# Graph-weighted attention, then adjacency convolution with batch and layer norms

A Trainium2 kernel in Tile, and a series of changes to it. Each change is traced through the code, then its result is given.

`fast_path` walks 16 batches of four-head attention in bursts of two units, where a unit is one batch, head pair, query half and 128-key chunk. `scores` puts both heads' key-by-query products in a two-bank PSUM tile, ScalarE takes `Exp` without a maximum, and `outputs` accumulates `po` on TensorE while VectorE sums `acc`. `normalise` and `residual` finish a group a few bursts later, and the next batch's `values`, `keys` and `graph_mm` steps are slotted between bursts with TensorE held in code order by `manual_schedule`. Later phases aggregate over the normalised adjacency, apply two linear layers with batch norm, and end in a residual and layer norm. Tile supplies the semaphores and slots, and a flag on the range of the softmax denominators sends the whole computation to `general_path` when the unshifted `Exp` is unsafe.

## The inputs

The reference program's inputs, by name, type and shape:

~~~text
x: float32 [16, 1024, 256]
adj: float32 [1024, 1024]
L0_gnn_para: float32 [1, 256, 32, 32]
L0_gnn_kv_w: float32 [256, 512]
L1_gnn_W1: float32 [512, 256]
L1_gnn_b1: float32 [512]
L1_gnn_g1: float32 [512]
L1_gnn_be1: float32 [512]
L1_gnn_W2: float32 [256, 512]
L1_gnn_b2: float32 [256]
L1_gnn_g2: float32 [256]
L1_gnn_be2: float32 [256]
~~~

## The kernel

This version passes the check below. Parts that the changes do not touch are left out, as marked.

~~~python
from contextlib import ExitStack
import numpy as np
import concourse.bass as bass
import concourse.tile as tile
from concourse import mybir
from concourse.masks import make_identity
from concourse._compat import with_exitstack
F32 = mybir.dt.float32
I32 = mybir.dt.int32
AF = mybir.ActivationFunctionType
ALU = mybir.AluOpType
AX = mybir.AxisListType
PSUM = bass.MemoryType.PSUM
DRAM = bass.MemoryType.DRAM
P = 128
HALF = 512
EPS = 1e-5
DEN_LIMIT = 1e25
@with_exitstack
def general_path(
    ctx: ExitStack,
    tc: tile.TileContext,
# ... lines 23 to 35 left out
):
    nc = tc.nc
    B, N, C = x.shape
    H = 4
    D = C // H
    NCH = N // P
    CC = C // P
    FH = W1.shape[0]
    HC = FH // P
    scale = float((1.0 + 1e-06) / (np.sqrt(D) + 1e-06))
    const = ctx.enter_context(tc.tile_pool(name="g_const", bufs=1))
    small = ctx.enter_context(tc.tile_pool(name="g_small", bufs=4))
    dram = ctx.enter_context(tc.tile_pool(name="g_scratch", bufs=1, space=DRAM))
    ps_s = ctx.enter_context(tc.tile_pool(name="g_ps_s", bufs=2, space=PSUM))
    ps_t = ctx.enter_context(tc.tile_pool(name="g_ps_t", bufs=2, space=PSUM))
    ps_o = ctx.enter_context(tc.tile_pool(name="g_ps_o", bufs=2, space=PSUM))
    def tile_s(name):
        return ps_s.tile([P, N], F32, tag="s", name=name)
    def tile_t(name):
        return ps_t.tile([P, HALF], F32, tag="t", name=name)
    def tile_o(name):
        return ps_o.tile([P, D], F32, tag="o", name=name)
    x1_d = [dram.tile([P, NCH, C], F32, tag=f"x1_{b}", name=f"x1_{b}") for b in range(B)]
    h_d = [dram.tile([P, HC, N], F32, tag=f"h_{b}", name=f"h_{b}") for b in range(B)]
    ident = const.tile([P, P], F32, name="ident")
    make_identity(nc, ident)
    mean_w = const.tile([P, P], F32, name="mean_w")
    nc.gpsimd.memset(mean_w, 1.0 / C)
    ones = const.tile([P, 1], F32, name="ones")
    nc.gpsimd.memset(ones, 1.0)
    mhalf = const.tile([P, NCH], F32, name="mhalf")
    nc.gpsimd.memset(mhalf, -0.5)
    def rsqrt(dst, src, eps):
        n = dst.shape[1]
        if eps:
            nc.gpsimd.tensor_scalar(dst, src, eps, None, ALU.add)
            src = dst
        nc.gpsimd.tensor_tensor(dst, src, mhalf[:, :n], ALU.pow)
    def layernorm(t, name):
        st = small.tile([P, NCH, 6], F32, tag="ln_st", name=f"st_{name}")
        mv = small.tile([P, NCH, 2], F32, tag="ln_mv", name=f"mv_{name}")
        rstd = small.tile([P, NCH], F32, tag="ln_rs", name=f"rs_{name}")
        for n in range(NCH):
            nc.vector.bn_stats(st[:, n, :], t[:, n, :])
            nc.vector.bn_aggr(mv[:, n, :], st[:, n, :])
        rsqrt(rstd, mv[:, :, 1], EPS)
        for n in range(NCH):
            nc.vector.tensor_scalar(
                t[:, n, :], t[:, n, :], mv[:, n, 0:1], rstd[:, n : n + 1], ALU.subtract, ALU.mult
            )
    cols = {}
    def load_columns():
        for name, src, k in (
            ("b1", b1, HC), ("g1", g1, HC), ("be1", be1, HC),
            ("b2", b2, CC), ("g2", g2, CC), ("be2", be2, CC),
        ):
            cols[name] = const.tile([P, k], F32, name=f"col_{name}")
            nc.gpsimd.dma_start(cols[name], src.rearrange("(k p) -> p k", p=P))
    w1T = const.tile([P, CC, FH], F32, name="w1T")
    w2T = const.tile([P, HC, C], F32, name="w2T")
    graph = ExitStack()
    adj_pool = graph.enter_context(tc.tile_pool(name="g_adj", bufs=1))
    adj_s = adj_pool.tile([P, NCH, N], F32, name="adj_s")
    with (
        tc.tile_pool(name="g_l0c", bufs=1) as l0c,
        tc.tile_pool(name="g_xp", bufs=3) as xp,
        tc.tile_pool(name="g_xTp", bufs=2) as xTp,
        tc.tile_pool(name="g_crp", bufs=1) as crp,
        tc.tile_pool(name="g_wgp", bufs=NCH) as wgp,
        tc.tile_pool(name="g_qkv", bufs=2) as qkv,
        tc.tile_pool(name="g_pp", bufs=3) as pp,
        tc.tile_pool(name="g_ptp", bufs=3) as ptp,
    ):
        para_s = l0c.tile([P, CC, N], F32, name="para_s")
        kvw_s = l0c.tile([P, CC, 2 * C], F32, name="kvw_s")
        st = {}
        def load_x(b):
            t = xp.tile([P, NCH, C], F32, tag="x", name=f"x_{b}")
            nc.sync.dma_start(t, x[b].rearrange("(n p) c -> p n c", p=P))
            st[b] = {"x": t}
# ... lines 116 to 120 left out
        def prologue(b):
# ... lines 122 to 124 left out
            def step(f, *a):
                steps.append((f, a))
            def begin():
                s["xT"] = xTp.tile([P, CC, N], F32, tag="xT", name=f"xT_{b}")
                csum = small.tile([P, NCH], F32, tag="csum", name=f"csum_{b}")
                nc.vector.tensor_reduce(csum, xt, AX.X, ALU.add)
                s["ncol"] = small.tile([P, NCH], F32, tag="ncol", name=f"ncol_{b}")
                nc.vector.tensor_scalar(s["ncol"], csum, -1.0 / C, None, ALU.mult)
            def transpose_x(c, half):
                pt = tile_t(f"pxT_{b}_{c}_{half}")
                for j in range(4):
                    nc.tensor.transpose(
                        pt[:, j * P : (j + 1) * P], xt[:, 4 * half + j, c * P : (c + 1) * P], ident
                    )
                nc.vector.tensor_copy(s["xT"][:, c, half * HALF : (half + 1) * HALF], pt)
            def row_means():
                ps = tile_s(f"pcr_{b}")
                for half in range(2):
                    hs = slice(half * HALF, (half + 1) * HALF)
                    for c in range(CC):
                        nc.tensor.matmul(
                            ps[:, hs], mean_w, s["xT"][:, c, hs], start=(c == 0), stop=(c == CC - 1)
                        )
                s["crow"] = crp.tile([P, N], F32, tag="crow", name=f"crow_{b}")
                nc.scalar.copy(s["crow"], ps)
            def weights(n):
                w = wgp.tile([P, N], F32, tag="wg", name=f"wg_{b}_{n}")
                nc.scalar.activation(w, s["crow"], AF.Abs, bias=s["ncol"][:, n : n + 1])
                nc.scalar.activation(w, w, AF.Tanh, scale=0.5)
                nc.vector.scalar_tensor_tensor(
                    w, w, 1.0, adj_s[:, n, :], op0=ALU.subtract, op1=ALU.mult
                )
                s["wg", n] = w
            def graph_mm(c, part):
                if part == 0:
                    s["pg"] = tile_s(f"pg_{b}_{c}")
                    if c == 0:
                        s["qT"] = qkv.tile([P, CC, N], F32, tag="qT", name=f"qT_{b}")
# ... lines 163 to 176 left out
            def keys(kc):
                if kc == 0:
                    s["kT"] = qkv.tile([P, CC, N], F32, tag="kT", name=f"kT_{b}")
                ps = tile_s(f"pk_{b}_{kc}")
                for c in range(CC):
                    for half in range(2):
                        hs = slice(half * HALF, (half + 1) * HALF)
                        nc.tensor.matmul(
                            ps[:, hs], kvw_s[:, c, kc * P : (kc + 1) * P], s["xT"][:, c, hs],
                            start=(c == 0), stop=(c == CC - 1),
                        )
                nc.scalar.copy(s["kT"][:, kc, :], ps)
            def values(pair):
                if pair == 0:
                    s["v"] = qkv.tile([P, NCH, C], F32, tag="v", name=f"v_{b}")
# ... lines 192 to 218 left out
        A = {}
        def scores(i):
            b, h, n = units[i]
            r = slice((h % 2) * D, (h % 2) * D + D)
            qT, kT = st[b]["qT"], st[b]["kT"]
            ps = tile_s(f"ps_{i}")
            for half in range(2):
                hs = slice(half * HALF, (half + 1) * HALF)
                nc.tensor.matmul(
                    ps[:, hs], qT[r, h // 2, n * P : (n + 1) * P], kT[r, h // 2, hs],
                    start=True, stop=True,
                )
            nmax = small.tile([P, 1], F32, tag="nmax", name=f"nmax_{i}")
            nc.vector.tensor_reduce(nmax, ps, AX.X, ALU.max, negate=True)
            p = pp.tile([P, N], F32, tag="p", name=f"p_{i}")
            den = small.tile([P, 1], F32, tag="den", name=f"den_{i}")
            nc.scalar.activation(p, ps, AF.Exp, bias=nmax, scale=1.0, accum_out=den)
            rden = small.tile([P, 1], F32, tag="rden", name=f"rden_{i}")
            nc.vector.reciprocal(rden, den)
            A[i] = {"p": p, "rden": rden}
        def transpose_p(i):
            p = A[i]["p"]
            pT = ptp.tile([P, NCH, P], F32, tag="pT", name=f"pT_{i}")
            for half in range(2):
# ... lines 243 to 251 left out
                else:
                    nc.scalar.copy(dst, pt)
            A[i]["pT"] = pT
        def outputs(i):
            b, h, n = units[i]
            s, a = st[b], A.pop(i)
            po = tile_o(f"po_{i}")
            hs = slice(h * D, (h + 1) * D)
            for m in range(NCH):
                nc.tensor.matmul(
                    po, a["pT"][:, m, :], s["v"][:, m, hs], start=(m == 0), stop=(m == NCH - 1)
                )
            xs = s["x"][:, n, hs]
            nc.vector.scalar_tensor_tensor(xs, po, a["rden"], xs, op0=ALU.mult, op1=ALU.add)
            if h == H - 1 and n == NCH - 1:
                layernorm(s["x"], f"l0_{b}")
                nc.gpsimd.dma_start(x1_d[b], s["x"])
                del st[b]
        load_x(1)
# ... lines 271 to 293 left out
    def transpose_weights(src, dst, rows, colsn, pool):
        t = pool.tile([P, rows // P, colsn], F32, name=f"wl_{rows}")
        nc.sync.dma_start(t, src.rearrange("(r p) c -> p r c", p=P))
        for c in range(colsn // P):
            pt = tile_t(f"pw_{rows}_{c}")
            for r in range(rows // P):
                nc.tensor.transpose(pt[:, r * P : (r + 1) * P], t[:, r, c * P : (c + 1) * P], ident)
            nc.vector.tensor_copy(dst[:, c, :], pt[:, :rows])
    bn1_st = const.tile([P, HC, 2 * B, 6], F32, name="bn1_st")
    bn2_st = const.tile([P, CC, 2 * B, 6], F32, name="bn2_st")
    with (
        tc.tile_pool(name="g_wl", bufs=1) as wl,
        tc.tile_pool(name="g_ah", bufs=1) as ah,
        tc.tile_pool(name="g_x1p", bufs=3) as x1p,
        tc.tile_pool(name="g_aggp", bufs=2) as aggp,
        tc.tile_pool(name="g_hp", bufs=2) as hp,
    ):
        transpose_weights(W1, w1T, FH, C, wl)
        transpose_weights(W2, w2T, C, FH, wl)
        rows = ah.tile([P, NCH], F32, name="rows")
        diag = ah.tile([P, NCH], F32, name="diag")
        deg = ah.tile([P, NCH], F32, name="deg")
        dinv = ah.tile([P, NCH], F32, name="dinv")
        scr = ah.tile([P, P], F32, name="scr")
        ahT = ah.tile([P, NCH, N], F32, name="ahT")
        for n in range(NCH):
# ... lines 320 to 323 left out
            )
            nc.vector.tensor_reduce(rows[:, n : n + 1], adj_s[:, n, :], AX.X, ALU.add)
        pcol = tile_o("pcol")
        for m in range(NCH):
            for n in range(NCH):
                nc.tensor.matmul(
                    pcol[:, m : m + 1], adj_s[:, n, m * P : (m + 1) * P], ones,
                    start=(n == 0), stop=(n == NCH - 1),
                )
# ... lines 333 to 337 left out
        for m in range(NCH):
            for half in range(2):
                pt = tile_t(f"pah_{m}_{half}")
                for j in range(4):
                    nc.tensor.transpose(
# ... lines 343 to 348 left out
        def aggregate(b):
            xt = x1p.tile([P, NCH, C], F32, tag="x1", name=f"x1l_{b}")
            nc.sync.dma_start(xt, x1_d[b])
            t = aggp.tile([P, CC, N], F32, tag="agg", name=f"agg_{b}")
            for c in range(CC):
                ps = tile_s(f"pagg_{b}_{c}")
                for m in range(NCH):
                    for half in range(2):
                        hs = slice(half * HALF, (half + 1) * HALF)
                        nc.tensor.matmul(
                            ps[:, hs], xt[:, m, c * P : (c + 1) * P], ahT[:, m, hs],
# ... lines 360 to 363 left out
        def linear1(b):
            t = agg.pop(b)
            ht = hp.tile([P, HC, N], F32, tag="h", name=f"hw_{b}")
            for k in range(HC):
                ps = tile_s(f"ph_{b}_{k}")
                for c in range(CC):
                    for half in range(2):
                        hs = slice(half * HALF, (half + 1) * HALF)
                        nc.tensor.matmul(
                            ps[:, hs], w1T[:, c, k * P : (k + 1) * P], t[:, c, hs],
# ... lines 374 to 376 left out
                for half in range(2):
                    nc.vector.bn_stats(
                        bn1_st[:, k, 2 * b + half, :], ht[:, k, half * HALF : (half + 1) * HALF]
                    )
            nc.gpsimd.dma_start(h_d[b], ht)
        for b in range(B):
            aggregate(b)
# ... lines 384 to 387 left out
    def batchnorm_coeffs(stats, gamma, k, name):
        mv = const.tile([P, k, 2], F32, name=f"{name}_mv")
        sg = const.tile([P, k], F32, name=f"{name}_sg")
        for j in range(k):
            nc.vector.bn_aggr(mv[:, j, :], stats[:, j].rearrange("p a s -> p (a s)"))
        rsqrt(sg, mv[:, :, 1], EPS)
        nc.vector.tensor_mul(sg, sg, gamma)
        return mv, sg
    with tc.tile_pool(name="g_o2p", bufs=1) as o2p:
        o2T = [
            o2p.tile([P, CC, N], F32, tag=f"o2_{b}", name=f"o2_{b}") for b in range(B)
        ]
        with tc.tile_pool(name="g_hl", bufs=3) as hl:
            mv1, sg1 = batchnorm_coeffs(bn1_st, cols["g1"], HC, "bn1")
            for b in range(B):
                ht = hl.tile([P, HC, N], F32, tag="hl", name=f"hl_{b}")
# ... lines 404 to 412 left out
                for c in range(CC):
                    ps = tile_s(f"po2_{b}_{c}")
                    for k in range(HC):
                        for half in range(2):
                            hs = slice(half * HALF, (half + 1) * HALF)
                            nc.tensor.matmul(
                                ps[:, hs], w2T[:, k, c * P : (c + 1) * P], ht[:, k, hs],
# ... lines 420 to 429 left out
        with tc.tile_pool(name="g_fin", bufs=4) as fin:
            mv2, sg2 = batchnorm_coeffs(bn2_st, cols["g2"], CC, "bn2")
            for b in range(B):
                xt = fin.tile([P, NCH, C], F32, tag="xf", name=f"xf_{b}")
# ... lines 434 to 440 left out
                for pair in range(NCH // 2):
                    pt = tile_t(f"pf_{b}_{pair}")
                    for j in range(2):
                        n = 2 * pair + j
                        for c in range(CC):
# ... lines 446 to 448 left out
                            )
                    xs = xt[:, 2 * pair : 2 * pair + 2, :].rearrange("p n c -> p (n c)")
                    nc.vector.tensor_add(xs, pt, xs)
                layernorm(xt, f"l1_{b}")
                nc.gpsimd.dma_start(out[b].rearrange("(n p) c -> p n c", p=P), xt)
@with_exitstack
def fast_path(
# ... lines 456 to 471 left out
):
    nc = tc.nc
    B, N, C = x.shape
    H = 4
    D = C // H
    NCH = N // P
    CC = C // P
    FH = W1.shape[0]
    HC = FH // P
    scale = float((1.0 + 1e-06) / (np.sqrt(D) + 1e-06))
    const = ctx.enter_context(tc.tile_pool(name="const", bufs=1))
    small = ctx.enter_context(tc.tile_pool(name="small", bufs=4))
    dram = ctx.enter_context(tc.tile_pool(name="scratch", bufs=1, space=DRAM))
    ps_s = ctx.enter_context(tc.tile_pool(name="ps_s", bufs=2, space=PSUM))
    ps_t = ctx.enter_context(tc.tile_pool(name="ps_t", bufs=2, space=PSUM))
    ps_o = ctx.enter_context(tc.tile_pool(name="ps_o", bufs=2, space=PSUM))
    def tile_s(name):
        return ps_s.tile([P, N], F32, tag="s", name=name)
    def tile_t(name):
        return ps_t.tile([P, HALF], F32, tag="t", name=name)
    def tile_o(name):
        return ps_o.tile([P, HALF], F32, tag="o", name=name)
    x1_d = [dram.tile([P, NCH, C], F32, tag=f"x1_{b}", name=f"x1_{b}") for b in range(B)]
    c_d = [dram.tile([1, N], F32, tag=f"c_{b}", name=f"c_{b}") for b in range(B)]
    den_d = [dram.tile([2, HALF], F32, tag=f"den_{g}", name=f"den_{g}") for g in range(B * H)]
    h_d = [dram.tile([P, HC, N], F32, tag=f"h_{b}", name=f"h_{b}") for b in range(B)]
    ident = const.tile([P, P], F32, name="ident")
    make_identity(nc, ident)
    ones = const.tile([P, D], F32, name="ones")
    nc.gpsimd.memset(ones, 1.0)
    mhalf = const.tile([P, NCH], F32, name="mhalf")
    nc.gpsimd.memset(mhalf, -0.5)
    def rsqrt(dst, src, eps):
        n = dst.shape[1]
        if eps:
            nc.gpsimd.tensor_scalar(dst, src, eps, None, ALU.add)
            src = dst
        nc.gpsimd.tensor_tensor(dst, src, mhalf[:, :n], ALU.pow)
    def layernorm(t, name):
        st = small.tile([P, NCH, 6], F32, tag="ln_st", name=f"st_{name}")
        mv = small.tile([P, NCH, 2], F32, tag="ln_mv", name=f"mv_{name}")
        rstd = small.tile([P, NCH], F32, tag="ln_rs", name=f"rs_{name}")
        for n in range(NCH):
            nc.vector.bn_stats(st[:, n, :], t[:, n, :])
            nc.vector.bn_aggr(mv[:, n, :], st[:, n, :])
        rsqrt(rstd, mv[:, :, 1], EPS)
        for n in range(NCH):
            nc.vector.tensor_scalar(
                t[:, n, :], t[:, n, :], mv[:, n, 0:1], rstd[:, n : n + 1], ALU.subtract, ALU.mult
            )
    cols = {}
    def load_columns():
        for name, src, k in (
            ("b1", b1, HC), ("g1", g1, HC), ("be1", be1, HC),
            ("b2", b2, CC), ("g2", g2, CC), ("be2", be2, CC),
        ):
            cols[name] = const.tile([P, k], F32, name=f"col_{name}")
            nc.gpsimd.dma_start(cols[name], src.rearrange("(k p) -> p k", p=P))
    graph = ExitStack()
    adj_pool = graph.enter_context(tc.tile_pool(name="adj", bufs=1))
    adj_s = adj_pool.tile([P, NCH, N], F32, name="adj_s")
    with (
        tc.tile_pool(name="l0c", bufs=1) as l0c,
        tc.tile_pool(name="xp", bufs=3) as xp,
        tc.tile_pool(name="xTp", bufs=1) as xTp,
        tc.tile_pool(name="crp", bufs=1) as crp,
        tc.tile_pool(name="wgp", bufs=NCH) as wgp,
        tc.tile_pool(name="qkv", bufs=2) as qkv,
        tc.tile_pool(name="pp", bufs=4) as pp,
        tc.tile_pool(name="accp", bufs=2) as accp,
        tc.tile_pool(name="rdp", bufs=1) as rdp,
        tc.tile_pool(name="op", bufs=2) as op,
    ):
        para_s = l0c.tile([P, CC, N], F32, name="para_s")
        kvw_s = l0c.tile([P, CC, 2 * C], F32, name="kvw_s")
        r_all = l0c.tile([P, B * H, 4, 2], F32, name="r_all")
        st = {}
        def load_x(b):
            t = xp.tile([P, NCH, C], F32, tag="x", name=f"x_{b}")
            nc.sync.dma_start(t, x[b].rearrange("(n p) c -> p n c", p=P))
            st[b] = {"x": t}
# ... lines 553 to 557 left out
        def prologue(b):
            s = st[b]
            xt = s["x"]
            first, steps, side = [], [], []
            def step(f, *a):
                steps.append((f, a))
            def begin():
                s["xT"] = xTp.tile([P, CC, N], F32, tag="xT", name=f"xT_{b}")
                csum = small.tile([P, NCH], F32, tag="csum", name=f"csum_{b}")
                nc.vector.tensor_reduce(csum, xt, AX.X, ALU.add)
                s["ccol"] = small.tile([P, NCH], F32, tag="ccol", name=f"ccol_{b}")
                nc.vector.tensor_scalar(s["ccol"], csum, 1.0 / C, None, ALU.mult)
                ncol = small.tile([P, NCH], F32, tag="ncol", name=f"ncol_{b}")
                nc.vector.tensor_scalar(ncol, csum, -1.0 / C, None, ALU.mult)
                nc.sync.dma_start(c_d[b].rearrange("o (n p) -> p (o n)", p=P), ncol)
                s["crow"] = crp.tile([P, N], F32, tag="crow", name=f"crow_{b}")
                nc.sync.dma_start(s["crow"], c_d[b][0].partition_broadcast(P))
            def transpose_x(c, half):
                if c == 0 and half == 0:
                    begin()
                pt = tile_t(f"pxT_{b}_{c}_{half}")
                for j in range(4):
                    nc.tensor.transpose(
                        pt[:, j * P : (j + 1) * P], xt[:, 4 * half + j, c * P : (c + 1) * P], ident
                    )
                nc.vector.tensor_copy(s["xT"][:, c, half * HALF : (half + 1) * HALF], pt)
            def weights_abs(n):
                w = wgp.tile([P, N], F32, tag="wg", name=f"wg_{b}_{n}")
                nc.scalar.activation(w, s["crow"], AF.Abs, bias=s["ccol"][:, n : n + 1])
                s["wg", n] = w
            def weights_tanh(n):
                w = s["wg", n]
                nc.scalar.activation(w, w, AF.Tanh, scale=0.5)
                nc.vector.scalar_tensor_tensor(
                    w, w, 1.0, adj_s[:, n, :], op0=ALU.subtract, op1=ALU.mult
                )
            def graph_mm(c, half, part):
                if part == 0:
                    s["pg"] = tile_t(f"pg_{b}_{c}_{half}")
                    if c == 0 and half == 0:
                        s["qT"] = qkv.tile([P, CC, N], F32, tag="qT", name=f"qT_{b}")
                ps = s["pg"]
                hs = slice(half * HALF, (half + 1) * HALF)
                for n in (2 * part, 2 * part + 1):
                    nc.tensor.matmul(
# ... lines 603 to 605 left out
                if part == 3:
                    q = s["qT"][:, c, hs]
                    nc.vector.scalar_tensor_tensor(
                        q, ps, -scale, para_s[:, c, hs], op0=ALU.mult, op1=ALU.mult
                    )
                    nc.scalar.activation(q, q, AF.Relu)
            def keys(kc, half):
                if kc == 0 and half == 0:
                    s["kT"] = qkv.tile([P, CC, N], F32, tag="kT", name=f"kT_{b}")
                ps = tile_t(f"pk_{b}_{kc}_{half}")
                hs = slice(half * HALF, (half + 1) * HALF)
                for c in range(CC):
                    nc.tensor.matmul(
                        ps, kvw_s[:, c, kc * P : (kc + 1) * P], s["xT"][:, c, hs],
                        start=(c == 0), stop=(c == CC - 1),
                    )
                nc.scalar.copy(s["kT"][:, kc, hs], ps)
            def values(pair):
                if pair == 0:
                    s["v"] = qkv.tile([P, NCH, C], F32, tag="v", name=f"v_{b}")
                pt = tile_t(f"pv_{b}_{pair}")
                for j in range(2):
                    n = 2 * pair + j
# ... lines 629 to 636 left out
            for c in range(CC):
                for half in range(2):
                    first.append((transpose_x, (c, half)))
            for i in range(4):
                step(values, i)
# ... lines 642 to 646 left out
            for n in range(NCH):
                side.append((weights_abs, (n,)))
                side.append((weights_tanh, (n,)))
            return first, steps, side
        PAIRS = H // 2
        units = [
            (b, pr, qh, m) for b in range(B) for pr in range(PAIRS) for qh in range(2)
            for m in range(NCH)
        ]
        PER = PAIRS * 2 * NCH
        A = {}
        G = {}
        def scores(i):
            b, pr, qh, m = units[i]
            qT, kT = st[b]["qT"], st[b]["kT"]
            ps = tile_s(f"ps_{i}")
            for hd in range(2):
                r = slice(hd * D, (hd + 1) * D)
                nc.tensor.matmul(
                    ps[:, hd * HALF : (hd + 1) * HALF], kT[r, pr, m * P : (m + 1) * P],
                    qT[r, pr, qh * HALF : (qh + 1) * HALF], start=True, stop=True,
                )
            p = pp.tile([P, N], F32, tag="p", name=f"p_{i}")
            nc.scalar.activation(p, ps, AF.Exp)
            A[i] = p
        def outputs(i):
            b, pr, qh, m = units[i]
            s, p = st[b], A.pop(i)
            if m == 0:
                G[b, pr, qh] = {
                    "po": tile_o(f"po_{i}"),
                    "acc": accp.tile([P, N], F32, tag="acc", name=f"acc_{i}"),
                }
            g = G[b, pr, qh]
            for hd in range(2):
                h = 2 * pr + hd
                nc.tensor.matmul(
                    g["po"][hd * D : (hd + 1) * D, :], s["v"][:, m, h * D : (h + 1) * D],
                    p[:, hd * HALF : (hd + 1) * HALF], start=(m == 0), stop=(m == NCH - 1),
                )
            if m == 0:
                g["p0"] = p
            elif m == 1:
                nc.vector.tensor_add(g["acc"], g.pop("p0"), p)
            else:
                nc.vector.tensor_add(g["acc"], g["acc"], p)
        def normalise(b, pr, qh):
            g = G[b, pr, qh]
            k = (b * PAIRS + pr) * 2 + qh
            den = tile_t(f"den_{k}")
            for hd in range(2):
                nc.tensor.matmul(
                    den[hd * D : (hd + 1) * D, :], ones,
                    g["acc"][:, hd * HALF : (hd + 1) * HALF], start=True, stop=True,
                )
            row = rdp.tile([P, HALF], F32, tag="drow", name=f"drow_{k}")
            nc.scalar.copy(row, den)
            for hd in range(2):
                nc.sync.dma_start(den_d[k][hd : hd + 1, :], row[hd * D : hd * D + 1, :])
            col = small.tile([P, 4, 2], F32, tag="dcol", name=f"dcol_{k}")
            for hd in range(2):
                nc.sync.dma_start(
                    col[:, :, hd], den_d[k][hd : hd + 1, :].rearrange("o (n p) -> p (o n)", p=P)
                )
            nc.vector.reciprocal(r_all[:, k], col)
            g["oT"] = op.tile([P, HALF], F32, tag="oT", name=f"oT_{k}")
            nc.scalar.copy(g["oT"], g["po"])
        def residual(b, pr, qh):
            g, s = G.pop((b, pr, qh)), st[b]
            k = (b * PAIRS + pr) * 2 + qh
            pt = tile_t(f"poT_{k}")
            for j in range(4):
                nc.tensor.transpose(
                    pt[:, j * P : (j + 1) * P], g["oT"][:, j * P : (j + 1) * P], ident
                )
            o = rdp.tile([P, 4, 2, D], F32, tag="o", name=f"o_{k}")
            nc.vector.tensor_mul(
                o, pt.rearrange("p (n h d) -> p n h d", h=2, d=D),
                r_all[:, k].unsqueeze(3).to_broadcast([P, 4, 2, D]),
            )
            xs = s["x"][:, 4 * qh : 4 * qh + 4, pr * P : (pr + 1) * P]
            nc.gpsimd.tensor_tensor(xs, xs, o.rearrange("p n h d -> p n (h d)"), ALU.add)
            if pr == PAIRS - 1 and qh == 1:
                layernorm(s["x"], f"l0_{b}")
                nc.gpsimd.dma_start(x1_d[b], s["x"])
                del st[b]
        def run(fs, k):
            for f, a in fs[:k]:
                f(*a)
            del fs[:k]
        BURST = 2
        bursts = [range(i, i + BURST) for i in range(0, len(units), BURST)]
        PERB = PER // BURST
        with tc.manual_schedule(engines={mybir.EngineType.PE}):
            load_x(1)
            first, steps, side = prologue(0)
            run(first, 4)
            while steps:
                run(side, 4)
                run(steps, 2)
            next_first, next_steps, next_side = prologue(1)
            run(next_first, 4)
            full, cols64 = {}, {}
            def back(j):
                run(cols64.get(j, []), 9)
                for i in bursts[j]:
                    outputs(i)
                b, pr, qh, m = units[bursts[j][-1]]
                if m == NCH - 1:
                    cols64.setdefault(j + 1, []).append((normalise, (b, pr, qh)))
                    full.setdefault(j + 5, []).append((residual, (b, pr, qh)))
            for j in range(len(bursts)):
                b, u = j // PERB, j % PERB
                for i in bursts[j]:
                    scores(i)
                if u == 0:
                    steps, side = next_steps, next_side
                    next_first, next_steps, next_side = [], [], []
                run(full.get(j, []), 9)
                if u == 5 and b + 2 < B:
                    load_x(b + 2)
                    next_first, next_steps, next_side = prologue(b + 2)
                run(side, 3)
                run(steps, 1 + u % 2)
                if u >= 10:
                    run(next_first, 1)
                if u == PERB - 1:
                    run(steps, 99)
# ... lines 775 to 778 left out
            for k in range(j, j + 6):
                run(cols64.get(k, []), 9)
                run(full.get(k, []), 9)
        top = l0c.tile([P, 2], F32, name="top")
        nc.vector.tensor_reduce(top[:, 0:1], r_all, AX.XYZ, ALU.max)
        nc.vector.tensor_reduce(top[:, 1:2], r_all, AX.XYZ, ALU.min)
        nc.vector.tensor_scalar(top[:, 0:1], top[:, 0:1], DEN_LIMIT, None, ALU.is_le)
        nc.vector.tensor_scalar(top[:, 1:2], top[:, 1:2], 1.0 / DEN_LIMIT, None, ALU.is_ge)
        pgood = tile_o("pgood")
        nc.tensor.matmul(pgood[0:1, 0:2], ones[:, 0:1], top, start=True, stop=True)
        good = l0c.tile([1, 1], F32, name="good")
        nc.vector.tensor_reduce(good, pgood[0:1, 0:2], AX.X, ALU.add)
        goodi = l0c.tile([1, 1], I32, name="goodi")
        nc.vector.tensor_copy(goodi, good)
        nc.gpsimd.dma_start(good_d, goodi)
    wt = ctx.enter_context(tc.tile_pool(name="wt", bufs=1, side="right"))
    w1T = wt.tile([P, CC, FH], F32, name="w1T")
    w2T = wt.tile([P, HC, C], F32, name="w2T")
    def transpose_weights(src, dst, rows, colsn, pool):
        t = pool.tile([P, rows // P, colsn], F32, name=f"wl_{rows}")
        nc.sync.dma_start(t, src.rearrange("(r p) c -> p r c", p=P))
        for c in range(colsn // P):
            pt = tile_t(f"pw_{rows}_{c}")
            for r in range(rows // P):
                nc.tensor.transpose(pt[:, r * P : (r + 1) * P], t[:, r, c * P : (c + 1) * P], ident)
            nc.vector.tensor_copy(dst[:, c, :], pt[:, :rows])
    bn1_st = const.tile([P, HC, 2 * B, 6], F32, name="bn1_st")
    bn2_st = const.tile([P, CC, 2 * B, 6], F32, name="bn2_st")
    with (
        tc.tile_pool(name="wl", bufs=1) as wl,
        tc.tile_pool(name="ah", bufs=1) as ah,
        tc.tile_pool(name="x1p", bufs=3) as x1p,
        tc.tile_pool(name="aggp", bufs=2) as aggp,
        tc.tile_pool(name="hp", bufs=2) as hp,
    ):
        transpose_weights(W1, w1T, FH, C, wl)
        transpose_weights(W2, w2T, C, FH, wl)
        rows = ah.tile([P, NCH], F32, name="rows")
        diag = ah.tile([P, NCH], F32, name="diag")
        deg = ah.tile([P, NCH], F32, name="deg")
        dinv = ah.tile([P, NCH], F32, name="dinv")
        scr = ah.tile([P, P], F32, name="scr")
        ahT = ah.tile([P, NCH, N], F32, name="ahT")
        for n in range(NCH):
# ... lines 823 to 826 left out
            )
            nc.vector.tensor_reduce(rows[:, n : n + 1], adj_s[:, n, :], AX.X, ALU.add)
        pcol = tile_o("pcol")
        for m in range(NCH):
            for n in range(NCH):
                nc.tensor.matmul(
                    pcol[:, m : m + 1], adj_s[:, n, m * P : (m + 1) * P], ones[:, 0:1],
                    start=(n == 0), stop=(n == NCH - 1),
                )
# ... lines 836 to 840 left out
        for m in range(NCH):
            for half in range(2):
                pt = tile_t(f"pah_{m}_{half}")
                for j in range(4):
                    nc.tensor.transpose(
# ... lines 846 to 851 left out
        def aggregate(b):
            xt = x1p.tile([P, NCH, C], F32, tag="x1", name=f"x1l_{b}")
            nc.sync.dma_start(xt, x1_d[b])
            t = aggp.tile([P, CC, N], F32, tag="agg", name=f"agg_{b}")
            for c in range(CC):
                ps = tile_s(f"pagg_{b}_{c}")
                for m in range(NCH):
                    for half in range(2):
                        hs = slice(half * HALF, (half + 1) * HALF)
                        nc.tensor.matmul(
                            ps[:, hs], xt[:, m, c * P : (c + 1) * P], ahT[:, m, hs],
# ... lines 863 to 866 left out
        def linear1(b):
            t = agg.pop(b)
            ht = hp.tile([P, HC, N], F32, tag="h", name=f"hw_{b}")
            for k in range(HC):
                ps = tile_s(f"ph_{b}_{k}")
                for c in range(CC):
                    for half in range(2):
                        hs = slice(half * HALF, (half + 1) * HALF)
                        nc.tensor.matmul(
                            ps[:, hs], w1T[:, c, k * P : (k + 1) * P], t[:, c, hs],
# ... lines 877 to 879 left out
                for half in range(2):
                    nc.vector.bn_stats(
                        bn1_st[:, k, 2 * b + half, :], ht[:, k, half * HALF : (half + 1) * HALF]
                    )
            nc.gpsimd.dma_start(h_d[b], ht)
        for b in range(B):
            aggregate(b)
# ... lines 887 to 890 left out
    def batchnorm_coeffs(stats, gamma, beta, k, name):
        mv = const.tile([P, k, 2], F32, name=f"{name}_mv")
        sg = const.tile([P, k], F32, name=f"{name}_sg")
        sh = const.tile([P, k], F32, name=f"{name}_sh")
        for j in range(k):
            nc.vector.bn_aggr(mv[:, j, :], stats[:, j].rearrange("p a s -> p (a s)"))
        rsqrt(sg, mv[:, :, 1], EPS)
        nc.vector.tensor_mul(sg, sg, gamma)
        nc.vector.tensor_mul(sh, mv[:, :, 0], sg)
        nc.vector.tensor_sub(sh, beta, sh)
        return sg, sh
    with (
        tc.tile_pool(name="o2p", bufs=1) as o2p,
        tc.tile_pool(name="fin", bufs=3) as fin,
    ):
        o2T = [
            o2p.tile([P, CC, N], F32, tag=f"o2_{b}", name=f"o2_{b}") for b in range(B)
        ]
        xf = {}
        def load_x1(b):
            xf[b] = fin.tile([P, NCH, C], F32, tag="xf", name=f"xf_{b}")
            nc.sync.dma_start(xf[b], x1_d[b])
        with tc.tile_pool(name="hl", bufs=2) as hl:
            sg1, sh1 = batchnorm_coeffs(bn1_st, cols["g1"], cols["be1"], HC, "bn1")
            for b in range(B):
                ht = hl.tile([P, HC, N], F32, tag="hl", name=f"hl_{b}")
# ... lines 917 to 922 left out
                for c in range(CC):
                    ps = tile_s(f"po2_{b}_{c}")
                    for k in range(HC):
                        for half in range(2):
                            hs = slice(half * HALF, (half + 1) * HALF)
                            nc.tensor.matmul(
                                ps[:, hs], w2T[:, k, c * P : (c + 1) * P], ht[:, k, hs],
                                start=(k == 0), stop=(k == HC - 1),
                            )
                    nc.vector.tensor_scalar(
                        o2T[b][:, c, :], ps, cols["b2"][:, c : c + 1], None, ALU.add
                    )
                    for half in range(2):
# ... lines 936 to 942 left out
        def residual2(b):
# ... lines 944 to 949 left out
            st = small.tile([P, NCH, 6], F32, tag="ln_st", name=f"st_l1_{b}")
            mv = small.tile([P, NCH, 2], F32, tag="ln_mv", name=f"mv_l1_{b}")
            for pair in range(NCH // 2):
                pt = tile_t(f"pf_{b}_{pair}")
                for j in range(2):
                    n = 2 * pair + j
                    for c in range(CC):
# ... lines 957 to 959 left out
                        )
                xs = xt[:, 2 * pair : 2 * pair + 2, :].rearrange("p n c -> p (n c)")
                nc.vector.tensor_add(xs, pt, xs)
                for n in (2 * pair, 2 * pair + 1):
                    nc.vector.bn_stats(st[:, n, :], xt[:, n, :])
                    nc.vector.bn_aggr(mv[:, n, :], st[:, n, :])
            rstd = small.tile([P, NCH], F32, tag="ln_rs", name=f"rs_l1_{b}")
            rsqrt(rstd, mv[:, :, 1], EPS)
            nmr = small.tile([P, NCH], F32, tag="ln_nm", name=f"nm_l1_{b}")
# ... lines 969 to 972 left out
        def finish(b, rstd, nmr):
            xt = xf.pop(b)
            for n in range(NCH):
                nc.scalar.activation(
                    xt[:, n, :], xt[:, n, :], AF.Identity,
                    bias=nmr[:, n : n + 1], scale=rstd[:, n : n + 1],
                )
            nc.gpsimd.dma_start(out[b].rearrange("(n p) c -> p n c", p=P), xt)
        before = None
        for b in range(B):
            if b not in xf:
                load_x1(b)
            now = residual2(b)
            if before is not None:
                finish(b - 1, *before)
            before = now
        finish(B - 1, *before)
def kernel_body(tc: tile.TileContext, *args):
    with tc.tile_pool(name="flag", bufs=1, space=DRAM) as flag:
        good_d = flag.tile([1, 1], I32, name="good_d")
        fast_path(tc, *args, good_d)
        good = tc.nc.values_load(good_d[0:1, 0:1], min_val=0, max_val=2 * P)
        with tc.If(good < 2 * P):
            general_path(tc, *args)
_INS = [
# ... lines 998 to 1000 left out
_OUTS = [((16, 1024, 256), "float32")]
def kernel(**inputs):
# ... lines 1003 to 1009 left out
    for name in _INS:
        a = _np.ascontiguousarray(inputs[name])
        arrays[f"in_{name}_dram"] = a
        args.append(nc.dram_tensor(f"in_{name}_dram", a.shape, _mybir.dt.from_np(a.dtype), kind="ExternalInput").ap())
    for i, (shape, dtype) in enumerate(_OUTS):
        dt = _mybir.dt.from_np(_np.dtype(dtype))
        args.append(nc.dram_tensor(f"out_{i}_dram", shape, dt, kind="ExternalOutput").ap())
# ... lines 1017 to 1021 left out
~~~

## The check

Each version is built for the chip and then run in the instruction-level simulator with its race detector on. The run must end, and the outputs must be finite and agree with the reference within bounds. A version can fail by a data race (a PSUM bank conflict among them), a semaphore race, a deadlock, NaN or inf, wrong values, a read of memory that it has not written, or a refusal by the build. The simulator fills memory that was never written with NaN and refuses most reads of bytes that still belong to an earlier tile. Tile gives a tile its slot at its first write; tiles of one tag take their slots in the order in which the code first writes them, while other ready work may be reordered; a deadlock over slots is found when the kernel is built.

## Change 1, to the kernel above

~~~diff
--- before.py
+++ after.py
@@ -660,12 +660,14 @@
             b, pr, qh, m = units[i]
             qT, kT = st[b]["qT"], st[b]["kT"]
             ps = tile_s(f"ps_{i}")
-            for hd in range(2):
-                r = slice(hd * D, (hd + 1) * D)
-                nc.tensor.matmul(
-                    ps[:, hd * HALF : (hd + 1) * HALF], kT[r, pr, m * P : (m + 1) * P],
-                    qT[r, pr, qh * HALF : (qh + 1) * HALF], start=True, stop=True,
-                )
+            for kh in range(2):
+                for hd in range(2):
+                    r = slice(hd * D, (hd + 1) * D)
+                    ks = slice(m * P + kh * D, m * P + (kh + 1) * D)
+                    nc.tensor.matmul(
+                        ps[kh * D : (kh + 1) * D, hd * HALF : (hd + 1) * HALF], kT[r, pr, ks],
+                        qT[r, pr, qh * HALF : (qh + 1) * HALF], start=True, stop=True,
+                    )
             p = pp.tile([P, N], F32, tag="p", name=f"p_{i}")
             nc.scalar.activation(p, ps, AF.Exp)
             A[i] = p
@@ -674,33 +676,43 @@
             s, p = st[b], A.pop(i)
             if m == 0:
                 G[b, pr, qh] = {
-                    "po": tile_o(f"po_{i}"),
+                    "po": [tile_o(f"po_{i}_{kh}") for kh in range(2)],
                     "acc": accp.tile([P, N], F32, tag="acc", name=f"acc_{i}"),
                 }
             g = G[b, pr, qh]
             for hd in range(2):
                 h = 2 * pr + hd
-                nc.tensor.matmul(
-                    g["po"][hd * D : (hd + 1) * D, :], s["v"][:, m, h * D : (h + 1) * D],
-                    p[:, hd * HALF : (hd + 1) * HALF], start=(m == 0), stop=(m == NCH - 1),
-                )
+                for kh in range(2):
+                    r = slice(kh * D, (kh + 1) * D)
+                    nc.tensor.matmul(
+                        g["po"][kh][hd * D : (hd + 1) * D, :], s["v"][r, m, h * D : (h + 1) * D],
+                        p[r, hd * HALF : (hd + 1) * HALF], start=(m == 0), stop=(m == NCH - 1),
+                    )
             if m == 0:
                 g["p0"] = p
             elif m == 1:
                 nc.vector.tensor_add(g["acc"], g.pop("p0"), p)
             else:
                 nc.vector.tensor_add(g["acc"], g["acc"], p)
+            if m == NCH - 1:
+                k = (b * PAIRS + pr) * 2 + qh
+                g["oT"] = op.tile([P, HALF], F32, tag="oT", name=f"oT_{k}")
+                nc.scalar.copy(g["oT"], g["po"][0])
+                nc.vector.tensor_add(g["oT"], g["po"][1], g["oT"])
         def normalise(b, pr, qh):
             g = G[b, pr, qh]
             k = (b * PAIRS + pr) * 2 + qh
-            den = tile_t(f"den_{k}")
+            den = [tile_t(f"den_{k}_{kh}") for kh in range(2)]
             for hd in range(2):
-                nc.tensor.matmul(
-                    den[hd * D : (hd + 1) * D, :], ones,
-                    g["acc"][:, hd * HALF : (hd + 1) * HALF], start=True, stop=True,
-                )
+                for kh in range(2):
+                    r = slice(kh * D, (kh + 1) * D)
+                    nc.tensor.matmul(
+                        den[kh][hd * D : (hd + 1) * D, :], ones[r, :],
+                        g["acc"][r, hd * HALF : (hd + 1) * HALF], start=True, stop=True,
+                    )
             row = rdp.tile([P, HALF], F32, tag="drow", name=f"drow_{k}")
-            nc.scalar.copy(row, den)
+            nc.scalar.copy(row, den[0])
+            nc.vector.tensor_add(row, den[1], row)
             for hd in range(2):
                 nc.sync.dma_start(den_d[k][hd : hd + 1, :], row[hd * D : hd * D + 1, :])
             col = small.tile([P, 4, 2], F32, tag="dcol", name=f"dcol_{k}")
@@ -709,8 +721,6 @@
                     col[:, :, hd], den_d[k][hd : hd + 1, :].rearrange("o (n p) -> p (o n)", p=P)
                 )
             nc.vector.reciprocal(r_all[:, k], col)
-            g["oT"] = op.tile([P, HALF], F32, tag="oT", name=f"oT_{k}")
-            nc.scalar.copy(g["oT"], g["po"])
         def residual(b, pr, qh):
             g, s = G.pop((b, pr, qh)), st[b]
             k = (b * PAIRS + pr) * 2 + qh
@@ -746,38 +756,37 @@
                 run(steps, 2)
             next_first, next_steps, next_side = prologue(1)
             run(next_first, 4)
-            full, cols64 = {}, {}
+            full, quarter = {}, {}
             def back(j):
-                run(cols64.get(j, []), 9)
                 for i in bursts[j]:
                     outputs(i)
                 b, pr, qh, m = units[bursts[j][-1]]
                 if m == NCH - 1:
-                    cols64.setdefault(j + 1, []).append((normalise, (b, pr, qh)))
-                    full.setdefault(j + 5, []).append((residual, (b, pr, qh)))
+                    quarter.setdefault(j + 2, []).append((normalise, (b, pr, qh)))
+                    full.setdefault(j + 4, []).append((residual, (b, pr, qh)))
             for j in range(len(bursts)):
                 b, u = j // PERB, j % PERB
                 for i in bursts[j]:
                     scores(i)
+                run(quarter.get(j, []), 9)
                 if u == 0:
                     steps, side = next_steps, next_side
                     next_first, next_steps, next_side = [], [], []
-                run(full.get(j, []), 9)
                 if u == 5 and b + 2 < B:
                     load_x(b + 2)
                     next_first, next_steps, next_side = prologue(b + 2)
                 run(side, 3)
-                run(steps, 1 + u % 2)
-                if u >= 10:
-                    run(next_first, 1)
-                if u == PERB - 1:
-                    run(steps, 99)
+                if u % 2:
+                    run(full.get(j, []), 9)
+                    run(steps, 3)
+                    if u >= 9:
+                        run(next_first, 1)
                 if j:
                     back(j - 1)
             j = len(bursts)
             back(j - 1)
-            for k in range(j, j + 6):
-                run(cols64.get(k, []), 9)
+            for k in range(j, j + 8):
+                run(quarter.get(k, []), 9)
                 run(full.get(k, []), 9)
         top = l0c.tile([P, 2], F32, name="top")
         nc.vector.tensor_reduce(top[:, 0:1], r_all, AX.XYZ, ALU.max)
~~~

The change splits the matmuls of `scores`, `outputs` and `normalise` into 64-row pieces with two `po` and two `den` tiles, moves the `oT` copy into `outputs`, and reorders the burst loop. Two things are to be checked: whether every `residual` queued in `full` is run after its `normalise`, and whether both `den` tiles can get slots of tag `t` given any `pg` group open at that point.

Groups end at u = 3, 7, 11 and 15, so the keys j + 2 for `normalise` and j + 4 for `residual` are odd. `if u % 2` admits the second, and the tail covers 257 and 259. Each `residual` follows its `normalise`.

`normalise` runs at u = 5, 9, 13 and, for the last group, 1 of the next batch, after 6, 12, 18 and 0 of 24 steps: eight `values` and `keys` calls and sixteen `graph_mm` parts. `pg` holds a slot of `t` from part 0 to the read at part 3. Part 3 uses weight tile 7, first made at u == 4, so six steps close no group: one is open, or all six are the other calls. Then twelve steps end on a closed group only with four parts run, and eighteen hold ten, two into a group.

TensorE keeps code order under `manual_schedule`. `pg` and `den[0]` fill both slots, so `den[1]`'s first matmul waits. `den[0]` is freed after its `hd == 1` matmul, `pg` after part 3, and both stand behind that matmul: a deadlock.

Verdict: it deadlocks.

Result: the version deadlocked.

~~~text
DeadlockException: Deadlock detected!
Tile x_3_1328 (needed by I-1329, InstDMACopy from kernel.py::551) is waiting for a slot of tag 'x' of pool 'xp' (bufs=3); all of that tag's slots are held by x_0_233, x_1_252, x_2_647.
Tile wg_2_0_1070 (needed by I-1071, InstActivation from kernel.py::586) is waiting for a slot of tag 'wg' of pool 'wgp' (bufs=8); all of that tag's slots are held by wg_1_0_455, wg_1_1_459, wg_1_2_477, wg_1_3_525, wg_1_4_529, wg_1_5_557, wg_1_6_599, wg_1_7_603.
Tile den_2_1_945 (needed by I-947, InstMatmult from kernel.py::709) is waiting for a slot of tag 't' of pool 'ps_t' (bufs=2); all of that tag's slots are held by den_2_0_944, pg_1_1_0_882.
If the tiles on a line above must be live at the same time, raise bufs= for their tag or give some of them another tag.
  line 1026, in kernel: with _tile.TileContext(nc) as tc:
~~~

## Change 2, to the kernel above

~~~diff
--- before.py
+++ after.py
@@ -693,14 +693,17 @@
         def normalise(b, pr, qh):
             g = G[b, pr, qh]
             k = (b * PAIRS + pr) * 2 + qh
-            den = tile_t(f"den_{k}")
+            den = [tile_t(f"den_{k}_{kh}") for kh in range(2)]
             for hd in range(2):
-                nc.tensor.matmul(
-                    den[hd * D : (hd + 1) * D, :], ones,
-                    g["acc"][:, hd * HALF : (hd + 1) * HALF], start=True, stop=True,
-                )
+                for kh in range(2):
+                    r = slice(kh * D, (kh + 1) * D)
+                    nc.tensor.matmul(
+                        den[kh][hd * D : (hd + 1) * D, :], ones[r, :],
+                        g["acc"][r, hd * HALF : (hd + 1) * HALF], start=True, stop=True,
+                    )
             row = rdp.tile([P, HALF], F32, tag="drow", name=f"drow_{k}")
-            nc.scalar.copy(row, den)
+            nc.scalar.copy(row, den[0])
+            nc.vector.tensor_add(row, den[1], row)
             for hd in range(2):
                 nc.sync.dma_start(den_d[k][hd : hd + 1, :], row[hd * D : hd * D + 1, :])
             col = small.tile([P, 4, 2], F32, tag="dcol", name=f"dcol_{k}")
~~~

The change makes `normalise` sum the denominators in two 64-row halves, each in its own `den` tile, and adds the halves into `row`. Two things are to be checked: whether two `den` tiles can hold slots of tag `t` together wherever `back` runs `normalise` among the `graph_mm` steps, and whether `row` holds the sum over all 128 partitions of `acc` for each head.

Tag `t` of `ps_t` has bufs=2. `graph_mm` takes `pg` at `part == 0` and reads it last at `part == 3`. Groups are normalised in loops u = 5, 9, 13 and, for the last group, 1 of the next batch, where `run(steps, 1 + u % 2)` has taken 9, 15, 21 and 3 of 24 steps: eight `values` and `keys` calls, sixteen parts. Nine steps hold at least one part, and not eight, since part 3 uses weight tile 7, first made at u == 4 after six steps. Only exactly four leave no group open. Fifteen steps then need eight parts and seven other calls, and 21 hold 13 or 14 parts, so a group is open.

TensorE keeps code order under `manual_schedule`. With `pg` and `den[0]` in the two slots, the first matmul into `den[1]` waits. `den[0]` is freed by `nc.scalar.copy(row, den[0])`, which needs the `hd == 1` matmul behind the waiting one, and `pg` by a part 3 further behind. The build deadlocks.

The sum is whole: `row` adds both 64-row halves of `acc`.

Verdict: it deadlocks.

Result: the version deadlocked.

~~~text
DeadlockException: Deadlock detected!
Tile x_3_1139 (needed by I-1140, InstDMACopy from kernel.py::551) is waiting for a slot of tag 'x' of pool 'xp' (bufs=3); all of that tag's slots are held by x_0_233, x_1_252, x_2_594.
Tile wg_2_0_935 (needed by I-936, InstActivation from kernel.py::586) is waiting for a slot of tag 'wg' of pool 'wgp' (bufs=8); all of that tag's slots are held by wg_1_0_451, wg_1_1_455, wg_1_2_476, wg_1_3_508, wg_1_4_512, wg_1_5_536, wg_1_6_566, wg_1_7_570.
Tile den_0_1_607 (needed by I-609, InstMatmult from kernel.py::700) is waiting for a slot of tag 't' of pool 'ps_t' (bufs=2); all of that tag's slots are held by den_0_0_606, pg_1_0_0_602.
If the tiles on a line above must be live at the same time, raise bufs= for their tag or give some of them another tag.
  line 1020, in kernel: with _tile.TileContext(nc) as tc:
~~~

## Change 3, to the kernel above

~~~diff
--- before.py
+++ after.py
@@ -660,12 +660,14 @@
             b, pr, qh, m = units[i]
             qT, kT = st[b]["qT"], st[b]["kT"]
             ps = tile_s(f"ps_{i}")
-            for hd in range(2):
-                r = slice(hd * D, (hd + 1) * D)
-                nc.tensor.matmul(
-                    ps[:, hd * HALF : (hd + 1) * HALF], kT[r, pr, m * P : (m + 1) * P],
-                    qT[r, pr, qh * HALF : (qh + 1) * HALF], start=True, stop=True,
-                )
+            for kh in range(2):
+                for hd in range(2):
+                    r = slice(hd * D, (hd + 1) * D)
+                    ks = slice(m * P + kh * D, m * P + (kh + 1) * D)
+                    nc.tensor.matmul(
+                        ps[kh * D : (kh + 1) * D, hd * HALF : (hd + 1) * HALF], kT[r, pr, ks],
+                        qT[r, pr, qh * HALF : (qh + 1) * HALF], start=True, stop=True,
+                    )
             p = pp.tile([P, N], F32, tag="p", name=f"p_{i}")
             nc.scalar.activation(p, ps, AF.Exp)
             A[i] = p
@@ -674,33 +676,43 @@
             s, p = st[b], A.pop(i)
             if m == 0:
                 G[b, pr, qh] = {
-                    "po": tile_o(f"po_{i}"),
+                    "po": [tile_o(f"po_{i}_{kh}") for kh in range(2)],
                     "acc": accp.tile([P, N], F32, tag="acc", name=f"acc_{i}"),
                 }
             g = G[b, pr, qh]
             for hd in range(2):
                 h = 2 * pr + hd
-                nc.tensor.matmul(
-                    g["po"][hd * D : (hd + 1) * D, :], s["v"][:, m, h * D : (h + 1) * D],
-                    p[:, hd * HALF : (hd + 1) * HALF], start=(m == 0), stop=(m == NCH - 1),
-                )
+                for kh in range(2):
+                    r = slice(kh * D, (kh + 1) * D)
+                    nc.tensor.matmul(
+                        g["po"][kh][hd * D : (hd + 1) * D, :], s["v"][r, m, h * D : (h + 1) * D],
+                        p[r, hd * HALF : (hd + 1) * HALF], start=(m == 0), stop=(m == NCH - 1),
+                    )
             if m == 0:
                 g["p0"] = p
             elif m == 1:
                 nc.vector.tensor_add(g["acc"], g.pop("p0"), p)
             else:
                 nc.vector.tensor_add(g["acc"], g["acc"], p)
+            if m == NCH - 1:
+                k = (b * PAIRS + pr) * 2 + qh
+                g["oT"] = op.tile([P, HALF], F32, tag="oT", name=f"oT_{k}")
+                nc.scalar.copy(g["oT"], g["po"][0])
+                nc.vector.tensor_add(g["oT"], g["po"][1], g["oT"])
         def normalise(b, pr, qh):
             g = G[b, pr, qh]
             k = (b * PAIRS + pr) * 2 + qh
-            den = tile_t(f"den_{k}")
+            den = [tile_t(f"den_{k}_{kh}") for kh in range(2)]
             for hd in range(2):
-                nc.tensor.matmul(
-                    den[hd * D : (hd + 1) * D, :], ones,
-                    g["acc"][:, hd * HALF : (hd + 1) * HALF], start=True, stop=True,
-                )
+                for kh in range(2):
+                    r = slice(kh * D, (kh + 1) * D)
+                    nc.tensor.matmul(
+                        den[kh][hd * D : (hd + 1) * D, :], ones[r, :],
+                        g["acc"][r, hd * HALF : (hd + 1) * HALF], start=True, stop=True,
+                    )
             row = rdp.tile([P, HALF], F32, tag="drow", name=f"drow_{k}")
-            nc.scalar.copy(row, den)
+            nc.scalar.copy(row, den[0])
+            nc.vector.tensor_add(row, den[1], row)
             for hd in range(2):
                 nc.sync.dma_start(den_d[k][hd : hd + 1, :], row[hd * D : hd * D + 1, :])
             col = small.tile([P, 4, 2], F32, tag="dcol", name=f"dcol_{k}")
@@ -709,8 +721,6 @@
                     col[:, :, hd], den_d[k][hd : hd + 1, :].rearrange("o (n p) -> p (o n)", p=P)
                 )
             nc.vector.reciprocal(r_all[:, k], col)
-            g["oT"] = op.tile([P, HALF], F32, tag="oT", name=f"oT_{k}")
-            nc.scalar.copy(g["oT"], g["po"])
         def residual(b, pr, qh):
             g, s = G.pop((b, pr, qh)), st[b]
             k = (b * PAIRS + pr) * 2 + qh
@@ -734,6 +744,7 @@
             for f, a in fs[:k]:
                 f(*a)
             del fs[:k]
+        FULL = {1: 4, 4: 4, 6: 4, 9: 4, 11: 4, 14: 4}
         BURST = 2
         bursts = [range(i, i + BURST) for i in range(0, len(units), BURST)]
         PERB = PER // BURST
@@ -746,38 +757,37 @@
                 run(steps, 2)
             next_first, next_steps, next_side = prologue(1)
             run(next_first, 4)
-            full, cols64 = {}, {}
+            full, quarter = {}, {}
             def back(j):
-                run(cols64.get(j, []), 9)
                 for i in bursts[j]:
                     outputs(i)
                 b, pr, qh, m = units[bursts[j][-1]]
                 if m == NCH - 1:
-                    cols64.setdefault(j + 1, []).append((normalise, (b, pr, qh)))
-                    full.setdefault(j + 5, []).append((residual, (b, pr, qh)))
+                    quarter.setdefault(j + 2, []).append((normalise, (b, pr, qh)))
+                    full.setdefault(j + 4, []).append((residual, (b, pr, qh)))
             for j in range(len(bursts)):
                 b, u = j // PERB, j % PERB
                 for i in bursts[j]:
                     scores(i)
+                run(quarter.get(j, []), 9)
                 if u == 0:
                     steps, side = next_steps, next_side
                     next_first, next_steps, next_side = [], [], []
-                run(full.get(j, []), 9)
                 if u == 5 and b + 2 < B:
                     load_x(b + 2)
                     next_first, next_steps, next_side = prologue(b + 2)
                 run(side, 3)
-                run(steps, 1 + u % 2)
-                if u >= 10:
-                    run(next_first, 1)
-                if u == PERB - 1:
-                    run(steps, 99)
+                if u in FULL:
+                    run(full.get(j, []), 9)
+                    run(steps, FULL[u])
+                    if u >= 9:
+                        run(next_first, 1 if u < 12 else 2)
                 if j:
                     back(j - 1)
             j = len(bursts)
             back(j - 1)
-            for k in range(j, j + 6):
-                run(cols64.get(k, []), 9)
+            for k in range(j, j + 8):
+                run(quarter.get(k, []), 9)
                 run(full.get(k, []), 9)
         top = l0c.tile([P, 2], F32, name="top")
         nc.vector.tensor_reduce(top[:, 0:1], r_all, AX.XYZ, ALU.max)
~~~

The change splits the attention matmuls into 64-row pieces with paired `po` and `den` tiles, and lets the burst loop run `residual`, `steps` and `next_first` only in bursts listed in `FULL`. Two things are to be checked: whether no `pg` group holds a slot of tag `t` when `normalise` first writes its `den` pair, and whether every key given to `full` is a burst at which its `residual` is run.

`normalise` runs at u = 5, 9, 13 and 1, ahead of that burst's steps, when 8, 12, 20 and 0 steps of the current list have been taken. `run(steps, FULL[u])` takes four at a time, as many as one `pg` group has parts, so the `den` pair is written only between such blocks. What decides lies at the second place.

Groups end at u = 3, 7, 11 and 15, so `full.setdefault(j + 4, [])` files their residuals under u = 7, 11, 15 and 3. `run(full.get(j, []), 9)` stands under `if u in FULL`, and `FULL` holds 1, 4, 6, 9, 11 and 14. Only the key at 11 is reached in the loop. The tail runs keys 256 to 263, which takes in 259 alone.

The store `nc.gpsimd.dma_start(x1_d[b], s["x"])` belongs to the group with `pr == PAIRS - 1 and qh == 1`, which ends at u = 15 and is filed under u = 3. It is skipped for batches 0 to 14. `aggregate(0)` then loads `x1_d[0]`, memory never written, and gets NaN.

Verdict: it produces NaN or inf.

Result: the version produced NaN or inf.

~~~text
NonfiniteError: x1_0_75 has 262144 nan elements, 100%
~~~

## Change 4, to the kernel above

This one passes the check and is taken as given; a later change starts from it.

~~~diff
--- before.py
+++ after.py
@@ -660,12 +660,14 @@
             b, pr, qh, m = units[i]
             qT, kT = st[b]["qT"], st[b]["kT"]
             ps = tile_s(f"ps_{i}")
-            for hd in range(2):
-                r = slice(hd * D, (hd + 1) * D)
-                nc.tensor.matmul(
-                    ps[:, hd * HALF : (hd + 1) * HALF], kT[r, pr, m * P : (m + 1) * P],
-                    qT[r, pr, qh * HALF : (qh + 1) * HALF], start=True, stop=True,
-                )
+            for kh in range(2):
+                for hd in range(2):
+                    r = slice(hd * D, (hd + 1) * D)
+                    ks = slice(m * P + kh * D, m * P + (kh + 1) * D)
+                    nc.tensor.matmul(
+                        ps[kh * D : (kh + 1) * D, hd * HALF : (hd + 1) * HALF], kT[r, pr, ks],
+                        qT[r, pr, qh * HALF : (qh + 1) * HALF], start=True, stop=True,
+                    )
             p = pp.tile([P, N], F32, tag="p", name=f"p_{i}")
             nc.scalar.activation(p, ps, AF.Exp)
             A[i] = p
@@ -674,33 +676,43 @@
             s, p = st[b], A.pop(i)
             if m == 0:
                 G[b, pr, qh] = {
-                    "po": tile_o(f"po_{i}"),
+                    "po": [tile_o(f"po_{i}_{kh}") for kh in range(2)],
                     "acc": accp.tile([P, N], F32, tag="acc", name=f"acc_{i}"),
                 }
             g = G[b, pr, qh]
             for hd in range(2):
                 h = 2 * pr + hd
-                nc.tensor.matmul(
-                    g["po"][hd * D : (hd + 1) * D, :], s["v"][:, m, h * D : (h + 1) * D],
-                    p[:, hd * HALF : (hd + 1) * HALF], start=(m == 0), stop=(m == NCH - 1),
-                )
+                for kh in range(2):
+                    r = slice(kh * D, (kh + 1) * D)
+                    nc.tensor.matmul(
+                        g["po"][kh][hd * D : (hd + 1) * D, :], s["v"][r, m, h * D : (h + 1) * D],
+                        p[r, hd * HALF : (hd + 1) * HALF], start=(m == 0), stop=(m == NCH - 1),
+                    )
             if m == 0:
                 g["p0"] = p
             elif m == 1:
                 nc.vector.tensor_add(g["acc"], g.pop("p0"), p)
             else:
                 nc.vector.tensor_add(g["acc"], g["acc"], p)
+            if m == NCH - 1:
+                k = (b * PAIRS + pr) * 2 + qh
+                g["oT"] = op.tile([P, HALF], F32, tag="oT", name=f"oT_{k}")
+                nc.scalar.copy(g["oT"], g["po"][0])
+                nc.vector.tensor_add(g["oT"], g["po"][1], g["oT"])
         def normalise(b, pr, qh):
             g = G[b, pr, qh]
             k = (b * PAIRS + pr) * 2 + qh
-            den = tile_t(f"den_{k}")
+            den = [tile_t(f"den_{k}_{kh}") for kh in range(2)]
             for hd in range(2):
-                nc.tensor.matmul(
-                    den[hd * D : (hd + 1) * D, :], ones,
-                    g["acc"][:, hd * HALF : (hd + 1) * HALF], start=True, stop=True,
-                )
+                for kh in range(2):
+                    r = slice(kh * D, (kh + 1) * D)
+                    nc.tensor.matmul(
+                        den[kh][hd * D : (hd + 1) * D, :], ones[r, :],
+                        g["acc"][r, hd * HALF : (hd + 1) * HALF], start=True, stop=True,
+                    )
             row = rdp.tile([P, HALF], F32, tag="drow", name=f"drow_{k}")
-            nc.scalar.copy(row, den)
+            nc.scalar.copy(row, den[0])
+            nc.vector.tensor_add(row, den[1], row)
             for hd in range(2):
                 nc.sync.dma_start(den_d[k][hd : hd + 1, :], row[hd * D : hd * D + 1, :])
             col = small.tile([P, 4, 2], F32, tag="dcol", name=f"dcol_{k}")
@@ -709,8 +721,6 @@
                     col[:, :, hd], den_d[k][hd : hd + 1, :].rearrange("o (n p) -> p (o n)", p=P)
                 )
             nc.vector.reciprocal(r_all[:, k], col)
-            g["oT"] = op.tile([P, HALF], F32, tag="oT", name=f"oT_{k}")
-            nc.scalar.copy(g["oT"], g["po"])
         def residual(b, pr, qh):
             g, s = G.pop((b, pr, qh)), st[b]
             k = (b * PAIRS + pr) * 2 + qh
@@ -734,6 +744,7 @@
             for f, a in fs[:k]:
                 f(*a)
             del fs[:k]
+        FULL = {1: 4, 4: 4, 6: 4, 9: 4, 11: 4, 14: 4}
         BURST = 2
         bursts = [range(i, i + BURST) for i in range(0, len(units), BURST)]
         PERB = PER // BURST
@@ -746,38 +757,40 @@
                 run(steps, 2)
             next_first, next_steps, next_side = prologue(1)
             run(next_first, 4)
-            full, cols64 = {}, {}
+            full, quarter = {}, {}
             def back(j):
-                run(cols64.get(j, []), 9)
                 for i in bursts[j]:
                     outputs(i)
                 b, pr, qh, m = units[bursts[j][-1]]
                 if m == NCH - 1:
-                    cols64.setdefault(j + 1, []).append((normalise, (b, pr, qh)))
-                    full.setdefault(j + 5, []).append((residual, (b, pr, qh)))
+                    quarter.setdefault(j + 2, []).append((normalise, (b, pr, qh)))
+                    k = j + 4
+                    while k % PERB not in FULL:
+                        k += 1
+                    full.setdefault(k, []).append((residual, (b, pr, qh)))
             for j in range(len(bursts)):
                 b, u = j // PERB, j % PERB
                 for i in bursts[j]:
                     scores(i)
+                run(quarter.get(j, []), 9)
                 if u == 0:
                     steps, side = next_steps, next_side
                     next_first, next_steps, next_side = [], [], []
-                run(full.get(j, []), 9)
                 if u == 5 and b + 2 < B:
                     load_x(b + 2)
                     next_first, next_steps, next_side = prologue(b + 2)
                 run(side, 3)
-                run(steps, 1 + u % 2)
-                if u >= 10:
-                    run(next_first, 1)
-                if u == PERB - 1:
-                    run(steps, 99)
+                if u in FULL:
+                    run(full.get(j, []), 9)
+                    run(steps, FULL[u])
+                    if u >= 9:
+                        run(next_first, 1 if u < 12 else 2)
                 if j:
                     back(j - 1)
             j = len(bursts)
             back(j - 1)
-            for k in range(j, j + 6):
-                run(cols64.get(k, []), 9)
+            for k in range(j, j + 8):
+                run(quarter.get(k, []), 9)
                 run(full.get(k, []), 9)
         top = l0c.tile([P, 2], F32, name="top")
         nc.vector.tensor_reduce(top[:, 0:1], r_all, AX.XYZ, ALU.max)
~~~

## Change 5, on top of change 4

~~~diff
--- before.py
+++ after.py
@@ -660,14 +660,12 @@
             b, pr, qh, m = units[i]
             qT, kT = st[b]["qT"], st[b]["kT"]
             ps = tile_s(f"ps_{i}")
-            for kh in range(2):
-                for hd in range(2):
-                    r = slice(hd * D, (hd + 1) * D)
-                    ks = slice(m * P + kh * D, m * P + (kh + 1) * D)
-                    nc.tensor.matmul(
-                        ps[kh * D : (kh + 1) * D, hd * HALF : (hd + 1) * HALF], kT[r, pr, ks],
-                        qT[r, pr, qh * HALF : (qh + 1) * HALF], start=True, stop=True,
-                    )
+            for hd in range(2):
+                r = slice(hd * D, (hd + 1) * D)
+                nc.tensor.matmul(
+                    ps[:, hd * HALF : (hd + 1) * HALF], kT[r, pr, m * P : (m + 1) * P],
+                    qT[r, pr, qh * HALF : (qh + 1) * HALF], start=True, stop=True,
+                )
             p = pp.tile([P, N], F32, tag="p", name=f"p_{i}")
             nc.scalar.activation(p, ps, AF.Exp)
             A[i] = p
~~~

The change returns `scores` to one matmul per head over all 128 key rows, leaving `outputs`, `normalise` and the burst order in their split form. Two things are to be checked: whether the two matmuls write every element of `ps` that the `Exp` activation reads, and whether the rows of `p` still match the key rows of `s["v"]` in each 64-row slice that `outputs` takes.

`ps` is 128 partitions by 1024 fp32, two 2 KiB banks. For each `hd`, 128 columns of `kT` are stationary, so the matmul writes all 128 partitions, and 512 columns of `qT` fill columns hd * 512 to hd * 512 + 511, one bank. The two matmuls cover all that `Exp` reads. The Trainium skill's PSUM page says the first matmul of a group, which `start=True` marks, clears bits only in the output's bank, and that different row tiles must not write one bank at once; heads 0 and 1 use rows 0-63 and 64-127 but different banks.

By `transpose_x`, column m * P + q of `xT`, and so of `kT`, is partition q of chunk m. Row q of `ps` is now key m * P + q. The removed form put column m * P + kh * D + i in row kh * D + i, the same row. `Exp` is elementwise, so `p[r]` still meets `s["v"][r, m]` key by key, and `oT` adds both halves.

Each unit still takes one `s` tile and one `p` tile, so no slot count moves.

Verdict: it passes the check.

Result: the version passed the check.

## Change 6, to the kernel above

~~~diff
--- before.py
+++ after.py
@@ -719,13 +719,8 @@
                 nc.tensor.transpose(
                     pt[:, j * P : (j + 1) * P], g["oT"][:, j * P : (j + 1) * P], ident
                 )
-            o = rdp.tile([P, 4, 2, D], F32, tag="o", name=f"o_{k}")
-            nc.vector.tensor_mul(
-                o, pt.rearrange("p (n h d) -> p n h d", h=2, d=D),
-                r_all[:, k].unsqueeze(3).to_broadcast([P, 4, 2, D]),
-            )
             xs = s["x"][:, 4 * qh : 4 * qh + 4, pr * P : (pr + 1) * P]
-            nc.gpsimd.tensor_tensor(xs, xs, o.rearrange("p n h d -> p n (h d)"), ALU.add)
+            nc.vector.tensor_add(xs, pt.rearrange("p (n c) -> p n c", c=P), xs)
             if pr == PAIRS - 1 and qh == 1:
                 layernorm(s["x"], f"l0_{b}")
                 nc.gpsimd.dma_start(x1_d[b], s["x"])
@@ -741,6 +736,7 @@
             load_x(1)
             first, steps, side = prologue(0)
             run(first, 4)
+            run(steps, 2)
             while steps:
                 run(side, 4)
                 run(steps, 2)
~~~

The change makes `residual` add the transposed `oT` in `pt` straight to `xs` on the vector engine, without the `o` tile, and runs two `steps` before the first loop. Two things are to be checked: whether every `wg` tile exists before the `graph_mm` part that reads it, and whether the values added to `xs` are attention outputs already divided by their softmax denominators.

Each round of the first loop calls `run(side, 4)`, finishing two weight tiles, before `run(steps, 2)`. The added call takes two steps early, from a list that opens with `values`. By the fourth round all 16 `side` entries have run, ahead of the ninth step. What decides lies at the second place.

`scores` writes `Exp` of the raw scores into `p`, and `outputs` accumulates `v` times `p` in `po` over eight values of `m`. `normalise` copies `po` into `oT` unscaled and stores the reciprocal denominators in `r_all[:, k]`. The removed `nc.vector.tensor_mul` was where `pt` met `r_all[:, k]`. Now `pt`, the transposed `oT`, is added to `xs`. The shapes agree, 4 by 128 columns, but the value is the attention output times the sum of 1024 exponentials.

That factor differs by query and head, and `x` itself does not carry it, so `layernorm` cannot cancel it. The flag only checks that `r_all` lies between 1e-25 and 1e25, so ordinary denominators keep this result, which is wrong.

Verdict: it gives wrong values.

Result: the version gave wrong values.

~~~text
output 0 (16, 1024, 256): relative error 1.270e+00 (under 2e-2 is asked for); farthest at (11, 283, 195): -6.807895660400391 for 1.9802333116531372
~~~
